# A change to a kernel

A Trainium2 kernel in raw Bass. Each change is traced through the code before it is run; then its result is given, and at the end why.

## The inputs

The reference program's inputs, by name, type and shape:

~~~text
x: float32 [12500, 64]
src: int32 [400000]
dst: int32 [400000]
edge_attr_32: float32 [400000, 32]
L0_gnn_W1: float32 [96, 64]
L0_gnn_b1: float32 [64]
L0_gnn_g1: float32 [64]
L0_gnn_be1: float32 [64]
L0_gnn_W2: float32 [64, 64]
L0_gnn_b2: float32 [64]
L0_gnn_Wu: float32 [128, 64]
L0_gnn_bu: float32 [64]
L0_gnn_gn: float32 [64]
L0_gnn_bn: float32 [64]
L1_gnn_W1: float32 [64, 256]
L1_gnn_b1: float32 [256]
L1_gnn_W2: float32 [256, 64]
L1_gnn_b2: float32 [64]
~~~

## The kernel

This version passes the check below. Parts that the changes do not touch are left out, as marked.

~~~python
import concourse.bass as bass
from concourse import mybir
from contextlib import ExitStack
def build_gnn(nc, x, src, dst, src_rows, dst_rows, dst_heads, head_cols, edge_pairs, edge_last, W1, b1, g1, be1, W2, b2, Wu, bu, gn, bn, M1, c1, M2, c2, out):
    f32, bf16, i32, i16 = mybir.dt.float32, mybir.dt.bfloat16, mybir.dt.int32, mybir.dt.int16
    ALU = mybir.AluOpType
    ACT = mybir.ActivationFunctionType
    X = mybir.AxisListType.X
    XY = mybir.AxisListType.XY
    EPS = 1e-5
    N, F = x.shape
    ED = edge_last.shape[1]
    BLOCKS, BC = src.shape[1], src.shape[2]
    EB = 128 * BC
    UN = 5
    ROUNDS = BLOCKS // UN
    WIN = 64
    WINDOWS = -(-N // WIN)
    H = M1.shape[1]
    HS = H // 128
    TP = max(t for t in range(1, 129) if N % t == 0)
    T = N // TP
    Q = 4
# ... lines 24 to 26 left out
    PAIRS = -(-BC // 2)
    E = BLOCKS * EB
    COLS = E // 128
    SLOTS = 64
    NT = -(-N // 128)
# ... lines 32 to 36 left out
    KC = COLS // 125
    KP = COLS // CHUNKS
    GP = 8
    GPS = 64 // GP
    GW = 128
# ... lines 42 to 45 left out
    with ctx:
        def sb(name, shape, dt=f32):
            return ctx.enter_context(nc.sbuf_tensor(name, shape, dt))
        def region(name, size):
            left = [sb(name, [128, size // 4]), 0]
            def view(shape, dt=f32):
                count = 1
                for n in shape[1:]:
                    count *= n
                words = (count * (2 if dt == bf16 else 4) + 3) // 4
                part = left[0][0:shape[0], left[1]:left[1] + words]
                left[1] += words
                assert left[1] <= size // 4, (name, left[1] * 4, size)
                if dt != f32:
                    part = part.bitcast(dt)[:, 0:count]
                if len(shape) > 2:
                    names = "abcd"[:len(shape) - 1]
                    part = part.rearrange(f"p ({' '.join(names)}) -> p {' '.join(names)}",
                                          **{k: n for k, n in zip(names[:-1], shape[1:-1])})
                return part
            def again(keep=0):
                left[1] = keep // 4
            return view, again
        def sem(name):
            return ctx.enter_context(nc.semaphore(name))
        ptab = nc.dram_tensor("layer0_rows", (N, F), f32, kind="Internal").ap()
# ... lines 72 to 75 left out
        src_all = sb("src_all", [128, BLOCKS, BC], i16)
        rel_all = sb("rel_all", [128, BLOCKS, BC], bf16)
        base_int = sb("base_int", [1, BLOCKS], i32)
# ... lines 79 to 104 left out
        ident = sb("ident", [128, 128])
        winf = sb("winf", [128, WIN], bf16)
# ... lines 107 to 111 left out
        gat = sb("gat", [128, UN, BC, F])
        oh = sb("oh", [128, UN, BC, WIN])
        st = sb("st", [128, UN, 3, BC])
        XB = T * F * 4
        UPD = XB + 5 * CH * F * 4 + 2 * Q * TP * 4
        SETUP = UPD + Q * F * 4
        CNT = 2 * GW * T * 2
        L1B = CNT + 3 * F * 4 + 2 * GP * (128 + 2 * T) * 2
        view, again = region("node_buffers", max(SETUP + 4 * (COLS + 1) + 2 * COLS + 2 + 3 * 4 * KP + 1024, XB + 3 * HS * Q * TP * 4,
# ... lines 121 to 128 left out
        again(XB + 3 * CH * F * 4 + 2 * Q * TP * 4)
        upd = view([TP, CH, F])
        rest = view([TP, CH, F])
        again(XB)
        iot = view([128, 128], i32)
        wint = view([128, WIN], i32)
# ... lines 135 to 140 stand in the diff
        cnt = view([128, 2, GW * T], bf16)
        raw = view([128, 3 * F])
        ohl = view([128, 2, GP // 2, 128, 2], bf16)
        ohk = view([128, 2, GP // 2, 2 * T, 2], bf16)
        keyl = view([128, TILES, 64], bf16)
        keyh = view([128, TILES, 64], bf16)
        again(UPD)
        slot_test = [view([128, 16, SLOTS], bf16) for _ in range(2)]
        again(SETUP)
# ... lines 150 to 156 left out
        again(SETUP)
        eq23 = [view([128, COLS], bf16) for _ in range(2)]
        again(SETUP)
        hol = view([125, 2, HQ // 2, 128, 2], bf16)
        hoh = view([125, 2, HQ // 2, NT, 2], bf16)
        view, again = region("edge_buffers", max(3 * F * T * 2, 38400))
        dst_all = view([128, BLOCKS, BC], i32)
        heads = view([128, BLOCKS, BC], i32)
        src_raw = view([128, BLOCKS, BC], i32)
        b2part = view([1, 3, F], bf16)
        b2left = view([1, 2, F])
        again(2 * COLS * 4)
# ... lines 169 to 171 left out
        key_cnt = view([125, HEAD * KC], bf16)
        key_lo = view([125, HEAD * KC], bf16)
        key_hi = view([125, HEAD * KC], bf16)
        tcol = view([128, 1])
        carry = view([NT, NT])
# ... lines 177 to 183 stand in the diff
        again()
        hparts = view([TP, T, 3, F], bf16)
        ps = ctx.enter_context(nc.psum_tensor("ps", [128, 8, 512], f32))
        zp, tp, mp, ag = ([ps[:, 2 * k + i, :] for i in range(2)] for k in range(4))
        x_t = x.rearrange("(t p) f -> p t f", p=TP)
        out_t = out.rearrange("(t p) f -> p t f", p=TP)
        ptab_t = ptab.rearrange("(t p) f -> p t f", p=TP)
        xtab_t = xtab.rearrange("(t p) f -> p t f", p=TP)
        htab_t = htab.rearrange("(t p) f -> p t f", p=TP)
        def bcast(a, n):
            return a.unsqueeze(2).broadcast_to([a.shape[0], a.shape[1], n])
        def per_tile(a, n):
            return a.unsqueeze(1).broadcast_to([a.shape[0], n, a.shape[1]])
        NORM = 15
        def wait(eng, semaphore, value):
            if not isinstance(value, int) or value > 0:
                eng.wait_ge(semaphore, value)
        def repeated(eng, count, body, lead=1):
            for g in range(lead):
                body(g)
            with eng.Fori(lead, count) as g:
                body(g)
        turns = {}
        def wait_alone(eng, name):
            if name not in turns:
                turns[name] = sem(f"turns_of_{name}")
            eng.sem_inc(turns[name], 1)
        HALF = 6
        RSTD = 12
        def rstd_step(v, k, total, y, t):
            if k == 0:
                return v.tensor_scalar(total, total, 1.0 / F, EPS, ALU.mult, ALU.add)
            if k == 1:
                return v.tensor_scalar(t.bitcast(i32), total.bitcast(i32), 1, None, ALU.logical_shift_right)
            if k == 2:
                return v.tensor_scalar(y.bitcast(i32), t.bitcast(i32), -1.0, float(0x5F3759DF), ALU.mult, ALU.add)
# ... lines 220 to 223 left out
            return v.scalar_tensor_tensor(y, t, 1.5, y, ALU.add, ALU.mult)
        def rstd(v, total, y, t, step, base):
            for k in range(RSTD):
                if k:
                    v.wait_ge(step, base + k)
                rstd_step(v, k, total, y, t).then_inc(step, 1)
            v.wait_ge(step, base + RSTD)
# ... lines 231 to 276 left out
        with nc.Block() as block:
# ... lines 278 to 334 left out
            def _(pool):
                pool.iota(iot[:, :], [[1, 128]], base=0, channel_multiplier=-1).then_inc(s_iota, 1)
                pool.iota(wint[:, :], [[1, WIN]], base=0, channel_multiplier=0).then_inc(s_iota, 1)
# ... lines 338 to 374 left out
            def _(v):
# ... lines 376 to 451 left out
                def column_keys():
                    v.wait_ge(s_cnt, HEAD)
                    v.wait_ge(s_headk, 16)
                    v.tensor_copy(key_cnt[:, :], zp[1][0:125, 0:HEAD * KC]).then_inc(s_hk, 1)
                    for w in range(HEAD):
                        v.tensor_scalar(node[:, w, :], head_k[:, :], float(w), None, ALU.add).then_inc(s_hk, 1)
                    v.wait_ge(s_hk, 1 + HEAD)
                    v.tensor_scalar(node_hi[:, :, :], node[:, :, :], 1.0 / 128, -63.5 / 128, ALU.mult, ALU.add).then_inc(s_hk, 1)
                    v.wait_ge(s_hk, 2 + HEAD)
                    v.tensor_scalar(node_hi[:, :, :], node_hi[:, :, :], float(3 << 22), float(3 << 22),
                                    ALU.add, ALU.subtract).then_inc(s_hk, 1)
                    v.wait_ge(s_hk, 3 + HEAD)
                    v.scalar_tensor_tensor(key_lo[:, :].rearrange("p (w k) -> p w k", w=HEAD), node_hi[:, :, :], -128.0,
                                           node[:, :, :], ALU.mult, ALU.add).then_inc(s_hk, 1)
# ... lines 466 to 501 left out
                v.tensor_copy(deg[:, :], zp[0][:, 0:NT]).then_inc(s_deg, 1)
                v.wait_ge(s_deg, 1)
                v.tensor_reduce(worst[:, 4:5], deg[:, :], X, ALU.max).then_inc(s_test, 1)
                v.wait_ge(s_tot, 1)
                v.tensor_copy(tcol[0:NT, :], zp[1][0:NT, 0:1]).then_inc(s_deg, 1)
# ... lines 507 to 509 left out
                for k, least in ((1, HEAD), (3, WIN), (4, SLOTS + 1)):
                    v.tensor_scalar(worst[:, k:k + 1], worst[:, k:k + 1], 1.0 - least, None, ALU.add).then_inc(s_test, 1)
                v.wait_ge(s_test, 9)
                v.tensor_reduce(worst[:, 5:6], worst[:, 0:5], X, ALU.max).then_inc(s_test, 1)
                v.wait_ge(s_tot, 2)
                v.tensor_copy(off_i[:, :], ag[1][:, 0:NT]).then_inc(s_deg, 1)
                v.wait_ge(s_wt, 1)
                v.tensor_reduce(worst_row[:, :], ag[0][0:1, 0:128], X, ALU.max).then_inc(s_test, 1)
# ... lines 518 to 520 left out
                v.tensor_copy(gb[:, :, :], zp[0][:, 0:3 * F].rearrange("p (k f) -> p k f", k=3)).then_inc(s_dstep, 1)
            @block.scalar
            def _(a):
                def square(g):
                    wait(a, s_cen, 2 * g + 1)
                    a.activation(sqc[:, :, :], xc[:, :, :], ACT.Square).then_inc(s_sqd, 1)
# ... lines 527 to 530 left out
                def columns(g, q):
# ... lines 532 to 534 left out
                    a.activation(cols[:, q % 2, :], tp[q % 2][:, 0:Q * TP], ACT.Copy).then_inc(s_cp, 1)
                def table_rows(g, q):
                    wait(a, s_pr, BQ * g + q + 1)
                    wait(a, s_ps[q], 16 * g)
                    a.activation(prow[:, q * Q:(q + 1) * Q, :],
                                 mp[q % 2][0:TP, 0:Q * F].rearrange("p (t f) -> p t f", t=Q),
                                 ACT.Copy).then_inc(s_prc, 1)
                def step(g):
                    last = g - 1
                    for q in range(BQ):
                        if q == min(2, BQ - 1) and g < CHUNKS:
                            square(g)
                        if g > 0:
                            columns(last, q)
                            if q:
                                table_rows(last, q - 1)
                    if g > 0:
                        table_rows(last, BQ - 1)
                    if g < CHUNKS:
                        relu(g)
                    if g == 1:
                        a.wait_ge(s_srcl, 16)
                        a.activation(src_all[:, :, :], src_raw[:, :, :], ACT.Copy).then_inc(s_src, 1)
                a.wait_ge(s_const, 15)
                for g in range(CHUNKS + 1):
                    step(g)
            @block.tensor
            def _(pe):
# ... lines 563 to 565 left out
                def turn(g, q):
                    wait(pe, s_cp, BQ * g + max(q - 1, 0))
                    for t in range(Q):
                        mm = pe.transpose(tp[q % 2][:, t * TP:(t + 1) * TP], hpad[:, q * Q + t, :],
                                          ident[0:TP, 0:TP])
                    mm.then_inc(s_tr, 1)
                def column_counts(w):
                    pe.wait_ge(s_eq, w + 1)
                    for k in range(KC):
                        mm = pe.matmul(zp[1][0:125, w * KC + k:w * KC + k + 1], eqs[w % 4][:, k * 125:(k + 1) * 125],
                                       one_col[:, :], start=True, stop=True)
                    mm.then_inc(s_cnt, 1)
                def column_products(i):
                    last = HEAD * KC // HQ - 1
                    pe.wait_ge(s_hoh, 3 * i + 3)
                    for q in range(HQ):
                        mm = pe.matmul(zp[0][:, 0:NT], hol[:, i % 2, q // 2, :, q % 2], hoh[:, i % 2, q // 2, :, q % 2],
                                       start=(i == 0 and q == 0), stop=(i == last and q == HQ - 1))
                    mm.then_inc(s_hist, 1)
# ... lines 585 to 589 left out
                def chunk(g):
                    wait(pe, s_pad, g + 1)
                    turn(g, 0)
                    for q in range(BQ):
# ... lines 594 to 597 left out
                        pe.matmul(mp[q % 2][0:TP, 0:Q * F], ones[:, 0:TP], b1q[:, :, :].rearrange("o t f -> o (t f)"),
                                  start=True, stop=False)
                        for t in range(Q):
                            mm = pe.matmul(mp[q % 2][0:TP, t * F:(t + 1) * F], cols[F:2 * F, q % 2, t * TP:(t + 1) * TP],
                                           w1n[F:2 * F, :], start=False, stop=(t == Q - 1))
                        mm.then_inc(s_pr, 1)
# ... lines 604 to 611 left out
                pe.matmul(zp[1][0:NT, 0:1], deg[:, :], onesm[:, 0:1], start=True, stop=True).then_inc(s_tot, 1)
                pe.matmul(ag[1][:, 0:NT], tri[:, :], deg[:, :], start=True, stop=False)
                pe.matmul(zp[0][:, 0:3 * F], ones[:, :], rows[:, 2:5, :].rearrange("o k f -> o (k f)"),
                          start=True, stop=True).then_inc(s_bp, 1)
                pe.wait_ge(s_deg, 3)
                pe.matmul(ag[1][:, 0:NT], onesm[0:NT, :], carry[:, :], start=False, stop=True).then_inc(s_tot, 1)
                pe.wait_ge(s_test, 10)
                pe.transpose(ag[0][0:1, 0:128], worst[:, 5:6], ident[:, :]).then_inc(s_wt, 1)
        def gather(pool, table, n, j, done):
            for c in range(BC):
# ... lines 622 to 641 stand in the diff
                mm = pe.matmul(o[:, k * 128:(k + 1) * 128], hT[:, j, k * 128:(k + 1) * 128], w2d[:, :],
                               start=False, stop=(k == PAIRS - 1), skip_group_check=True)
            if BC % 2:
                k = BC // 2
# ... lines 646 to 654 stand in the diff
            return v.tensor_tensor(oh[:, j, :, :], per_tile(winf[:, :], BC), bcast(rel, WIN), ALU.is_equal)
        def block_of(t, n):
            return t[:, n, :] if isinstance(n, int) else t[:, bass.ds(n, 1), :].rearrange("p o c -> p (o c)")
        def load_edges(sp, n, j, done):
            def of(t):
                return t[n, :, :] if isinstance(n, int) else t[bass.ds(n, 1), :, :].rearrange("o k e -> (o k) e")
            sp.dma_start(ea[:, j, 0:(BC // 2) * 128], of(edge_pairs)).then_inc(done, 16)
# ... lines 662 to 686 stand in the diff
        g_ea = [sem(f"l0_edges_loaded{j}") for j in range(UN)]
        g_gat = [sem(f"rows_gathered{j}") for j in range(UN)]
        g_ep = sem("l0_edge_products")
        g_z = sem("l0_z_ready")
        g_sq = sem("l0_z_squared")
        g_red = sem("l0_squares_summed")
        g_ra = sem("l0_rstd_first_steps")
        g_rb = sem("l0_rstd_last_steps")
        g_n = sem("l0_z_normalised")
        g_t = sem("l0_z_transposed")
        g_h = sem("l0_hidden_ready")
        g_m = sem("l0_second_products")
        g_msg = sem("l0_messages_ready")
# ... lines 700 to 779 stand in the diff
                    if there(n):
                        wait(v, g_ra if k else g_red, n * HALF + k if k else n + 1)
                        rstd_step(v, k, st[:, s, 0, :], st[:, s, 1, :], st[:, s, 2, :]).then_inc(g_ra, 1)
                def last_step(k, s, n):
# ... lines 784 to 802 stand in the diff
                    if there(n3):
                        wait(v, g_sum, n3 + 1 - UN)
                        one_hot(v, s3, block_of(rel_all, n3)).then_inc(g_oh, 1)
                    last_step(2, s2, n2)
                    first_step(2, s1, n1)
# ... lines 808 to 831 stand in the diff
            x_done, x_idx, x_gat, x_rel = map(gsem, ("block_done", "index_ready", "rows_gathered", "window_steps"))
            x_oh, x_sum, x_add = map(gsem, ("one_hot_ready", "window_summed", "sums_added"))
            if layer == 0:
                x_ea, x_ep, x_z, x_sq, x_st = map(gsem, ("edges_loaded", "edge_products", "z_ready", "squared", "rstd_steps"))
                x_n, x_t, x_h, x_m, x_msg = map(gsem, ("normalised", "transposed", "hidden_ready", "second_products", "messages_ready"))
            x_dst = gsem("dst_loaded")
            def sync(sp):
                with sp.Fori(0, BLOCKS) as n:
                    sp.wait_ge(x_done, n + 1)
                    sp.dma_start(dst_n[:, :], block_of(dst, n)).then_inc(x_dst, 16)
                    if layer == 0:
                        load_edges(sp, n, 0, x_ea)
            def gpsimd(pool):
                with pool.Fori(0, BLOCKS) as n:
                    pool.wait_ge(x_idx, n + 1)
                    wait_alone(pool, "gpsimd")
                    gather(pool, table, n, 0, x_gat)
            def scalar(a):
                with a.Fori(0, BLOCKS) as n:
                    a.wait_ge(x_done, n + 1)
                    indices(a, n, 0).then_inc(x_idx, 1)
                    if layer == 0:
                        a.wait_ge(x_z, n + 1)
                        a.activation(sq[:, 0, :, :], gat[:, 0, :, :], ACT.Square).then_inc(x_sq, 1)
                        a.wait_ge(x_t, n + 1)
                        a.activation(hT[:, 0, :], tp[0][:, 0:PAIRS * 128], ACT.Silu,
                                     bias=gcol[:, 1:2], scale=gcol[:, 0:1]).then_inc(x_h, 1)
                        a.wait_ge(x_m, n + 1)
                        a.activation(msg[:, 0, :, :], mp[0][:, 0:BC * F].rearrange("p (c f) -> p c f", c=BC),
                                     ACT.Silu).then_inc(x_msg, 1)
            def tensor(pe):
                with pe.Fori(0, BLOCKS) as n:
                    if layer == 0:
                        pe.wait_ge(x_ea, 32 * n + 32)
                        pe.wait_ge(x_done, n + 1)
                        edge_products(pe, 0).then_inc(x_ep, 1)
# ... lines 868 to 870 left out
                        second_products(pe, 0).then_inc(x_m, 1)
                        pe.wait_ge(x_msg, n + 1)
                    else:
                        pe.wait_ge(x_gat, n * (16 * BC) + 16 * BC)
                    wait_alone(pe, "tensor")
                    with pe.Fori(0, WINDOWS) as w:
# ... lines 877 to 883 stand in the diff
                v.sem_inc(x_add, 1)
                with v.Fori(0, BLOCKS) as n:
                    v.wait_ge(x_dst, 16 * n + 16)
                    v.memset(wbase[:, :], 0.0).then_inc(x_rel, 1)
                    if layer == 0:
                        v.wait_ge(x_ep, n + 1)
                        v.wait_ge(x_gat, n * (16 * BC) + 16 * BC)
                        z = gat[:, 0, :, :]
                        v.tensor_tensor(z, zp[0][:, 0:BC * F].rearrange("p (c f) -> p c f", c=BC), z,
                                        ALU.add).then_inc(x_z, 1)
                        v.wait_ge(x_sq, n + 1)
                        v.tensor_reduce(st[:, 0, 0, :], sq[:, 0, :, :], X, ALU.add).then_inc(x_st, 1)
                        v.wait_ge(x_st, n * (RSTD + 1) + 1)
                        rstd(v, st[:, 0, 0, :], st[:, 0, 1, :], st[:, 0, 2, :], x_st, n * (RSTD + 1) + 1)
                        v.tensor_tensor(zn[:, 0, 0:BC, :], z, bcast(st[:, 0, 1, :], F), ALU.mult).then_inc(x_n, 1)
                    with v.Fori(0, WINDOWS) as w:
# ... lines 900 to 903 left out
                        v.wait_ge(x_sum, k + 1)
                        one_hot(v, 0, reln[:, :]).then_inc(x_oh, 1)
                        v.tensor_scalar(wbase[:, :], wbase[:, :], float(WIN), None, ALU.add).then_inc(x_rel, 1)
                        v.wait_ge(x_sum, k + 2)
                        v.wait_ge(x_add, k + 1)
                        to = cT[0:F, bass.ds(w * WIN, WIN)]
                        v.tensor_tensor(to, to, ag[0][0:F, 0:WIN], ALU.add).then_inc(x_add, 1)
# ... lines 911 to 934 left out
        general(0, ptab)
# ... lines 936 to 965 left out
        far = [t[:, :, :, :].rearrange("p j c f -> p (j c f)")[:, 1024:1024 + GB // 2 * BC] for t in (gat, oh)]
# ... lines 967 to 969 left out
        with nc.Block() as block:
# ... lines 971 to 1000 left out
            def _(pe):
                def update(g):
                    for q in range(BQ):
                        wait(pe, u_w, BQ * g + q + 1)
                        wait(pe, u_s, BQ * g + max(q - 1, 0))
                        for t in range(Q):
                            o = mp[q % 2][0:TP, t * F:(t + 1) * F]
                            pe.matmul(o, ones[:, 0:TP], rows[:, 1, :], start=True, stop=False)
                            mm = pe.matmul(o, cols[:, q % 2, t * TP:(t + 1) * TP], wu[:, :],
                                           start=False, stop=True)
                        mm.then_inc(u_u, 1)
                def turn_rows(g):
                    wait(pe, u_h, g + 1)
                    for q in range(BQ):
                        wait(pe, u_cp, BQ * g + max(q - 1, 0))
                        for t in range(Q):
                            mm = pe.transpose(tp[q % 2][0:F, t * TP:(t + 1) * TP], prow[:, q * Q + t, :],
                                              ident[0:TP, 0:TP])
                        mm.then_inc(u_t, 1)
                def turn_keys(c):
# ... lines 1021 to 1023 left out
                    for k in range(len(batches_of_tiles[c])):
                        for e, to in ((0, zp), (1, ag)):
                            for h in range(2):
                                mm = pe.matmul(to[k // 8][h * 64:(h + 1) * 64, k % 8 * 64:(k % 8 + 1) * 64],
                                               held(c)[:, k, :, e], identb[:, h:128:2], start=True, stop=True)
                    mm.then_inc(u_kt, 1)
                def step(g):
                    if g > 1:
                        turn_keys(g - 2)
                    update(g)
                    if g > 0:
                        turn_rows(g - 1)
# ... lines 1036 to 1041 left out
            def _(a):
                def silu(g):
                    for q in range(BQ):
                        wait(a, u_u, BQ * g + q + 1)
                        wait(a, u_c, 2 * g - 1)
                        a.activation(upd[:, q * Q:(q + 1) * Q, :],
                                     mp[q % 2][0:TP, 0:Q * F].rearrange("p (t f) -> p t f", t=Q),
                                     ACT.Silu).then_inc(u_s, 1)
                def square(g, k):
                    wait(a, u_c, 2 * g + k + 1)
                    a.activation(sqc[:, :, :], xc[:, :, :], ACT.Square).then_inc(u_q, 1)
# ... lines 1053 to 1077 left out
                def step(g):
                    if g > 0:
                        square(g - 1, 0)
                    silu(g)
                    if g > 1:
                        middle_part(g - 2)
                    if g > 0:
                        square(g - 1, 1)
                        table_rows(g - 1)
                    if g > 1:
                        copy_keys(g - 2)
# ... lines 1089 to 1098 left out
            def _(v):
                def mean_of(of, base):
                    v.tensor_reduce(stat[:, 0, :], of, X, ALU.add).then_inc(u_v, 1)
# ... lines 1102 to 1104 left out
                def scale(base, g, k):
                    v.wait_ge(u_q, 2 * g + k + 1)
                    v.tensor_reduce(stat[:, 2, :], sqc[:, :, :], X, ALU.add).then_inc(u_v, 1)
# ... lines 1108 to 1110 left out
                    v.tensor_tensor(xc[:, :, :], xc[:, :, :], bcast(stat[:, 3, :], F), ALU.mult).then_inc(u_v, 1)
# ... lines 1112 to 1116 left out
                def mask(c):
# ... lines 1118 to 1121 left out
                    v.tensor_tensor(test, iol[:, 0:SLOTS, 0].unsqueeze(1).broadcast_to([128, n, SLOTS]),
                                    bcast(deg[:, tiles], SLOTS), ALU.is_lt).then_inc(u_low1, 1)
# ... lines 1124 to 1126 left out
                def chunk(g):
# ... lines 1128 to 1132 left out
                    v.tensor_tensor(xc[:, :, :], upd[:, :, :], bcast(stat[:, 1, :], F), ALU.subtract).then_inc(u_c, 1)
# ... lines 1134 to 1140 left out
                    v.tensor_tensor(xc[:, :, :], xc[:, :, :], per_tile(gb[0:TP, 1, :], CH), ALU.add).then_inc(u_x, 1)
                    wait(v, u_x, 3 * g + 2)
                    v.tensor_tensor(xg, xg, xc[:, :, :], ALU.add).then_inc(u_x, 1)
                    wait(v, u_x, 3 * g + 3)
                    mean_of(xg, second)
                    v.tensor_tensor(xc[:, :, :], xg, bcast(stat[:, 1, :], F), ALU.subtract).then_inc(u_c, 1)
                    scale(second, g, 1)
                v.wait_ge(u_dst, 32)
                for k in range(2):
                    v.tensor_scalar(far[k], far[k].bitcast(i32), float(T0 * 128), float(WIN), ALU.is_ge, ALU.mult).then_inc(u_far, 1)
                for k in range(2):
                    rel = rel_all[:, k * (GB // 2):(k + 1) * (GB // 2), :]
                    v.wait_ge(u_far, k + 1)
                    v.tensor_tensor(rel, rel, far[k].rearrange("p (n c) -> p n c", c=BC), ALU.add).then_inc(u_far, 1)
# ... lines 1155 to 1173 left out
        L0_ROWS = ROUNDS * 16 * BC
        k_oh = sem("l1_one_hot_ready")
        k_sum = sem("l1_window_summed")
        k_add = sem("l1_sums_added")
# ... lines 1178 to 1185 left out
        built = [ps[:, 2 * k:2 * k + 2, 0:4 * T] for k in range(2)]
        wide = ps[:, 4, 0:3 * F]
        turned = ps[0:F, 5, 0:GW]
        agl = [ps[:, 6 + k, :] for k in range(2)]
# ... lines 1190 to 1196 left out
        def two(body):
# ... lines 1198 to 1201 left out
        def tiles(eng, body):
            repeated(eng, ITER - 1, two(body))
            two(body)(ITER - 1)
# ... lines 1205 to 1208 left out
        with nc.Block() as block:
            @block.gpsimd
            def _(pool):
                def step(r, j):
                    n = r * UN + j
                    wait(pool, k_idx, n + 1)
                    wait(pool, k_sum, n - UN + 1)
                    wait_alone(pool, "gpsimd")
                    gather(pool, htab, n, j, g_gat[j])
                def both(r):
                    for j in range(UN):
                        step(r, j)
# ... lines 1221 to 1223 left out
            def _(a):
                def index(r, j):
                    n = r * UN + j
                    wait(a, k_sum, n - UN + 1)
# ... lines 1228 to 1248 left out
                    raw_sums(TILES - 1)
            @block.tensor
            def _(pe):
                def sums(r, j):
                    n = r * UN + j
# ... lines 1254 to 1260 stand in the diff
                        wait(pe, d_raw, d)
                    for t in range(lo, hi):
                        mm = pe.matmul(wide, cnt[0:TP, s, t:t + (GW - 1) * T + 1:T],
                                       hparts[:, t, :, :].rearrange("p k f -> p (k f)"), start=(t == 0), stop=(t == T - 1))
                    if hi == T:
                        mm.then_inc(d_sum, 1)
                def turn(d):
                    wait(pe, d_raw, d + 1)
                    wait(pe, d_add, d)
                    for k in range(3):
                        mm = pe.matmul(turned, raw[:, k * F:(k + 1) * F], ident[:, :], start=(k == 0), stop=(k == 2))
                    mm.then_inc(d_turn, 1)
                def pairs(d, ch):
# ... lines 1274 to 1276 left out
                    for i in range(4):
                        k = (ch % 2) * 4 + i
                        mm = pe.matmul(built[ch % 2][:, i // 2, (i % 2) * 2 * T:(i % 2 + 1) * 2 * T],
                                       ohl[:, ch // 2 % 2, k // 2, :, k % 2], ohk[:, ch // 2 % 2, k // 2, :, k % 2],
                                       start=True, stop=True)
                    mm.then_inc(d_use, 1)
# ... lines 1283 to 1298 left out
            def _(v):
                def hots(r, j):
                    n = r * UN + j
                    wait(v, k_sum, n + 1 - UN)
                    one_hot(v, j, block_of(rel_all, n)).then_inc(k_oh, 1)
                def add_block(r, j, groups):
                    n = r * UN + j
# ... lines 1306 to 1312 stand in the diff
                    wait(v, d_add, d)
                    at = (T0 + d) * 128
                    to = cT[0:F, at:at + GW] if isinstance(d, int) else cT[0:F, bass.ds(at, GW)]
                    v.tensor_tensor(to, to, turned, ALU.add).then_inc(d_add, 1)
                def spread(keys, d, g, n):
# ... lines 1318 to 1356 left out
        hp = [[ps[:, HS * k + h, 0:Q * TP] for h in range(HS)] for k in range(HB)]
        op = [ps[0:TP, HS * HB + k, 0:Q * F] for k in range(2)]
# ... lines 1359 to 1364 left out
        with nc.Block() as block:
# ... lines 1366 to 1373 left out
            def _(pe):
                def second(q, b):
                    wait(pe, e_r, HS * b + HS)
                    wait(pe, e_x, b + 1 - slot_back(q, 2))
                    for t in range(Q):
                        for h in range(HS):
                            mm = pe.matmul(op[q % 2][:, t * F:(t + 1) * F], hid[:, q % HB, h, t * TP:(t + 1) * TP],
                                           m2[:, h, :], start=(h == 0), stop=(h == HS - 1))
                    mm.then_inc(e_o, 1)
# ... lines 1383 to 1403 left out
            def _(v):
                def chunk(g):
                    for q, b in batches(g):
                        xb = xs[:, bass.ds(b * Q, Q), :]
                        wait(v, e_ld[q], g * 16 + 16)
                        v.tensor_tensor(xb, xb, per_tile(gb[0:TP, 2, :], Q), ALU.add).then_inc(e_c, 1)
                        wait(v, e_c, b + 1)
                        wait(v, e_o, b + 1)
                        v.tensor_tensor(xb, xb, op[q % 2].rearrange("p (t f) -> p t f", t=Q), ALU.add).then_inc(e_x, 1)
# ... lines 1413 to 1421 left out
BLOCK_COLUMNS = 5
INPUTS = ["x", "src", "dst", "src_rows", "dst_rows", "dst_heads", "head_cols", "edge_pairs", "edge_last", "L0_gnn_W1", "L0_gnn_b1", "L0_gnn_g1", "L0_gnn_be1", "L0_gnn_W2", "L0_gnn_b2",
          "L0_gnn_Wu", "L0_gnn_bu", "L0_gnn_gn", "L0_gnn_bn", "L1_gnn_W1", "L1_gnn_b1", "L1_gnn_W2", "L1_gnn_b2"]
def kernel(x, src, dst, edge_attr_32, **weights):
# ... lines 1426 to 1429 left out
    edges = 128 * BLOCK_COLUMNS
# ... lines 1431 to 1455 left out
~~~

## The check

Each version is built for the chip and then run in the instruction-level simulator with its race detector on. The run must end, and the outputs must be finite and agree with the reference within bounds. A version can fail by a data race, a semaphore race, a deadlock, NaN or inf, wrong values, a read of memory that it has not written, or a refusal by the build. The simulator fills memory that was never written with NaN and refuses most reads of bytes that still belong to an earlier tile.

## Change 1, to the kernel above

~~~diff
--- before.py
+++ after.py
@@ -135,6 +135,8 @@
         iol_i = view([128, 256], i32)
         ioh_i = view([128, 4 * T], i32)
         again(XB)
+        zn = view([128, UN, 2 * PAIRS, F])
+        again(XB)
         HB = 3
         hid = view([128, HB, HS, Q * TP])
         again()
@@ -177,7 +179,6 @@
         again()
         ea = view([2 * ED, UN, PAIRS * 128])
         zb = view([128, UN, BC, F])
-        zn = view([128, 2, 2 * PAIRS, F])
         sq = view([128, 2, BC, F])
         hT = view([128, UN, PAIRS * 128])
         msg = view([128, UN, BC, F])
@@ -622,20 +623,22 @@
                 pool.indirect_dma_start(
                     out=gat[:, j, c, :], out_offset=None, in_=table[:, :],
                     in_offset=bass.IndirectOffsetOnAxis(ap=idx[:, j, c:c + 1], axis=0)).then_inc(done, 16)
-        def edge_products(pe, j):
+        def edge_products(pe, j, o=None):
+            o = zp[0] if o is None else o
             for k in range(PAIRS):
                 two = 2 * k + 1 < BC
-                mm = pe.matmul(zp[j % 2][:, 2 * k * F:(2 * k + 1 + two) * F],
+                mm = pe.matmul(o[:, 2 * k * F:(2 * k + 1 + two) * F],
                                ea[0:(1 + two) * ED, j, k * 128:(k + 1) * 128],
                                w1e[0:(1 + two) * ED, 0:(1 + two) * F], start=True, stop=True)
             return mm
-        def transposes(pe, j):
+        def transposes(pe, j, o=None):
+            o = tp[0] if o is None else o
             for k in range(PAIRS):
-                mm = pe.transpose(tp[j % 2][:, k * 128:(k + 1) * 128],
-                                  zn[:, j % 2, 2 * k:2 * k + 2, :].rearrange("p c f -> p (c f)"), ident[:, :])
+                mm = pe.transpose(o[:, k * 128:(k + 1) * 128],
+                                  zn[:, j, 2 * k:2 * k + 2, :].rearrange("p c f -> p (c f)"), ident[:, :])
             return mm
-        def second_products(pe, j):
-            o = mp[j % 2]
+        def second_products(pe, j, o=None):
+            o = mp[0] if o is None else o
             pe.matmul(o[:, 0:BC * F], ones_b[:, :], b2rep[:, :, :].rearrange("o c f -> o (c f)"),
                       start=True, stop=False, skip_group_check=True)
             for k in range(BC // 2):
@@ -646,9 +649,9 @@
                 mm = pe.matmul(o[:, k * 128:k * 128 + F], hT[0:F, j, k * 128:(k + 1) * 128],
                                w2d[0:F, 0:F], start=False, stop=True, skip_group_check=True)
             return mm
-        def window_sums(pe, j, rows_of, to=ag):
+        def window_sums(pe, j, rows_of, to):
             for c in range(BC):
-                mm = pe.matmul(to[j % 2][0:F, 0:WIN], rows_of[:, c, :], oh[:, j, c, :],
+                mm = pe.matmul(to[0:F, 0:WIN], rows_of[:, c, :], oh[:, j, c, :],
                                start=(c == 0), stop=(c == BC - 1))
             return mm
         def one_hot(v, j, rel):
@@ -662,25 +665,29 @@
             sp.dma_start(ea[0:ED, j, (BC // 2) * 128:], of(edge_last)).then_inc(done, 16)
         def indices(a, n, j):
             return a.activation(idx[:, j, :], block_of(src_all, n), ACT.Copy)
-        def add_sums(v, n, j, of=ag):
+        def add_sums(v, n, of):
             b = v.value_load(base_int[0:1, bass.ds(n, 1)], min_val=0, max_val=N)
             to = cT[0:F, bass.ds(b, WIN)]
-            return v.tensor_tensor(to, to, of[j % 2][0:F, 0:WIN], ALU.add)
+            return v.tensor_tensor(to, to, of[0:F, 0:WIN], ALU.add)
         def before(j):
             return 1 if j == 0 else 2
-        def lagged(r, j, lag):
-            r2, j2 = r + (j - lag) // UN, (j - lag) % UN
-            return r2, j2, r2 * UN + j2
+        DB = 2 * UN
+        def lagged(e, j, lag):
+            return (j - lag) % UN, e * DB + j - lag
+        def rows_before(e, j):
+            return 2 * e + j // UN
         def there(n):
             return not isinstance(n, int) or 0 <= n < BLOCKS
-        def rounds(eng, step, lag, lead=1):
-            for j in range(lead * UN):
-                step(j // UN, j % UN)
-            with eng.Fori(lead, ROUNDS - 1) as r:
-                for j in range(UN):
-                    step(r, j)
-            for j in range(UN + lag):
-                step(ROUNDS - 1, j)
+        def rounds(eng, step, lag, lead=2):
+            whole = BLOCKS // DB
+            for e in range(lead):
+                for j in range(DB):
+                    step(e, j)
+            with eng.Fori(lead, whole) as e:
+                for j in range(DB):
+                    step(e, j)
+            for j in range(BLOCKS - whole * DB + lag):
+                step(whole, j)
         def flagged(eng):
             return eng.value_load(flag[0:1, 0:1], min_val=0, max_val=1)
         g_idx = sem("l0_index_ready")
@@ -700,80 +707,87 @@
         g_oh = sem("l0_one_hot_ready")
         g_sum = sem("l0_window_summed")
         g_add = sem("l0_sums_added")
+        RED, RSTD1, RSTD2, TURN, HID, SECOND, MSG, HOT, WSUM, WADD = 1, 2, 3, 5, 6, 7, 8, 8, 10, 11
+        EARLY = 1
         with nc.Block() as block:
             @block.sync
             def _(sp):
-                def step(r, j):
-                    n = r * UN + j
-                    wait(sp, g_ep, n - UN + 1)
-                    load_edges(sp, n, j, g_ea[j])
+                def step(e, j):
+                    s, n = lagged(e, j, 0)
+                    if there(n):
+                        wait(sp, g_ep, n - UN + 1)
+                        load_edges(sp, n, s, g_ea[s])
                 with sp.If(flagged(sp) == 0):
-                    rounds(sp, step, 0)
+                    rounds(sp, step, 0, lead=1)
             @block.gpsimd
             def _(pool):
-                def step(r, j):
-                    n = r * UN + j
-                    wait(pool, g_idx, n + 1)
-                    wait(pool, g_z, n - UN + 1)
-                    wait_alone(pool, "gpsimd")
-                    gather(pool, ptab, n, j, g_gat[j])
+                def step(e, j):
+                    s, n = lagged(e, j, 0)
+                    if there(n):
+                        wait(pool, g_idx, n + 1)
+                        wait(pool, g_z, n - UN + 1)
+                        wait_alone(pool, "gpsimd")
+                        gather(pool, ptab, n, s, g_gat[s])
                 with pool.If(flagged(pool) == 0):
-                    rounds(pool, step, 0)
+                    rounds(pool, step, 0, lead=1)
             @block.tensor
             def _(pe):
-                def step(r, j):
-                    _, s, n = lagged(r, j, 3)
+                def edges(e, j):
+                    s, n = lagged(e, j, 0)
+                    if there(n):
+                        wait(pe, g_ea[s], rows_before(e, j) * 32 + 32)
+                        wait(pe, g_z, n + 1 - 2)
+                        edge_products(pe, s, zp[j % 2]).then_inc(g_ep, 1)
+                def step(e, j):
+                    s, n = lagged(e, j, TURN)
                     if there(n):
                         wait(pe, g_n, n + 1)
-                        wait(pe, g_h, n + 1 - before(s))
-                        transposes(pe, s).then_inc(g_t, 1)
-                    _, s, n = lagged(r, j, 4)
+                        wait(pe, g_h, n + 1 - 2)
+                        transposes(pe, s, tp[(j - TURN) % 2]).then_inc(g_t, 1)
+                    s, n = lagged(e, j, SECOND)
                     if there(n):
                         wait(pe, g_h, n + 1)
-                        wait(pe, g_msg, n + 1 - before(s))
-                        second_products(pe, s).then_inc(g_m, 1)
-                    q, s, n = lagged(r, j, -1)
-                    if there(n):
-                        wait(pe, g_ea[s], q * 32 + 32)
-                        wait(pe, g_z, n + 1 - before(s))
-                        edge_products(pe, s).then_inc(g_ep, 1)
-                    _, s, n = lagged(r, j, 5)
+                        wait(pe, g_msg, n + 1 - 2)
+                        second_products(pe, s, mp[(j - SECOND) % 2]).then_inc(g_m, 1)
+                    edges(e, j + EARLY)
+                    s, n = lagged(e, j, WSUM)
                     if there(n):
                         wait(pe, g_msg, n + 1)
                         wait(pe, g_oh, n + 1)
-                        wait(pe, g_add, n + 1 - before(s))
-                        window_sums(pe, s, msg[:, s, :, :]).then_inc(g_sum, 1)
+                        wait(pe, g_add, n + 1 - 2)
+                        window_sums(pe, s, msg[:, s, :, :], ag[(j - WSUM) % 2]).then_inc(g_sum, 1)
                 pe.wait_ge(s_zero, 1)
                 with pe.If(flagged(pe) == 0):
-                    pe.wait_ge(g_ea[0], 32)
-                    edge_products(pe, 0).then_inc(g_ep, 1)
-                    rounds(pe, step, 5, lead=2)
+                    for j in range(EARLY):
+                        edges(0, j)
+                    rounds(pe, step, WSUM)
             @block.scalar
             def _(a):
-                def step(r, j):
-                    _, s, n = lagged(r, j, 0)
+                def step(e, j):
+                    s, n = lagged(e, j, 0)
                     if there(n):
                         wait(a, g_z, n + 1)
-                        wait(a, g_red, n + 1 - before(s))
-                        a.activation(sq[:, s % 2, :, :], zb[:, s, :, :], ACT.Square).then_inc(g_sq, 1)
+                        wait(a, g_red, n + 1 - 2)
+                        a.activation(sq[:, j % 2, :, :], zb[:, s, :, :], ACT.Square).then_inc(g_sq, 1)
                         if there(n + UN):
                             indices(a, n + UN, s).then_inc(g_idx, 1)
-                    _, s, n = lagged(r, j, 3)
+                    s, n = lagged(e, j, HID)
                     if there(n):
                         wait(a, g_t, n + 1)
                         wait(a, g_m, n + 1 - UN)
-                        a.activation(hT[:, s, :], tp[s % 2][:, 0:PAIRS * 128], ACT.Silu,
+                        a.activation(hT[:, s, :], tp[(j - HID) % 2][:, 0:PAIRS * 128], ACT.Silu,
                                      bias=gcol[:, 1:2], scale=gcol[:, 0:1]).then_inc(g_h, 1)
-                    _, s, n = lagged(r, j, 4)
+                    s, n = lagged(e, j, MSG)
                     if there(n):
                         wait(a, g_m, n + 1)
                         wait(a, g_sum, n + 1 - UN)
-                        a.activation(msg[:, s, :, :], mp[s % 2][:, 0:BC * F].rearrange("p (c f) -> p c f", c=BC),
+                        a.activation(msg[:, s, :, :],
+                                     mp[(j - MSG) % 2][:, 0:BC * F].rearrange("p (c f) -> p c f", c=BC),
                                      ACT.Silu).then_inc(g_msg, 1)
                 with a.If(flagged(a) == 0):
                     for j in range(UN):
                         indices(a, j, j).then_inc(g_idx, 1)
-                    rounds(a, step, 4, lead=2)
+                    rounds(a, step, MSG)
             @block.vector
             def _(v):
                 def first_step(k, s, n):
@@ -784,19 +798,20 @@
                     if there(n):
                         wait(v, g_rb if k else g_ra, n * HALF + (k if k else HALF))
                         rstd_step(v, HALF + k, st[:, s, 0, :], st[:, s, 1, :], st[:, s, 2, :]).then_inc(g_rb, 1)
-                def step(r, j):
-                    q, s, n = lagged(r, j, 0)
-                    _, s1, n1 = lagged(r, j, 1)
-                    _, s2, n2 = lagged(r, j, 2)
-                    _, s3, n3 = lagged(r, j, 3)
-                    _, s6, n6 = lagged(r, j, 6)
+                def step(e, j):
+                    s, n = lagged(e, j, 0)
+                    sr, nr = lagged(e, j, RED)
+                    s1, n1 = lagged(e, j, RSTD1)
+                    s2, n2 = lagged(e, j, RSTD2)
+                    s3, n3 = lagged(e, j, HOT)
+                    s6, n6 = lagged(e, j, WADD)
                     last_step(0, s2, n2)
                     first_step(0, s1, n1)
                     if there(n):
                         wait(v, g_ep, n + 1)
-                        wait(v, g_gat[s], q * (16 * BC) + 16 * BC)
+                        wait(v, g_gat[s], rows_before(e, j) * (16 * BC) + 16 * BC)
                         wait(v, g_n, n + 1 - UN)
-                        v.tensor_tensor(zb[:, s, :, :], zp[s % 2][:, 0:BC * F].rearrange("p (c f) -> p c f", c=BC),
+                        v.tensor_tensor(zb[:, s, :, :], zp[j % 2][:, 0:BC * F].rearrange("p (c f) -> p c f", c=BC),
                                         gat[:, s, :, :], ALU.add).then_inc(g_z, 1)
                     last_step(1, s2, n2)
                     first_step(1, s1, n1)
@@ -808,24 +823,24 @@
                     if there(n6):
                         wait(v, g_sum, n6 + 1)
                         wait(v, g_add, n6)
-                        add_sums(v, n6, s6).then_inc(g_add, 1)
+                        add_sums(v, n6, ag[(j - WADD) % 2]).then_inc(g_add, 1)
                     last_step(3, s2, n2)
                     first_step(3, s1, n1)
-                    if there(n):
-                        wait(v, g_sq, n + 1)
-                        v.tensor_reduce(st[:, s, 0, :], sq[:, s % 2, :, :], X, ALU.add).then_inc(g_red, 1)
+                    if there(nr):
+                        wait(v, g_sq, nr + 1)
+                        v.tensor_reduce(st[:, sr, 0, :], sq[:, (j - RED) % 2, :, :], X, ALU.add).then_inc(g_red, 1)
                     for k in range(4, HALF):
                         last_step(k, s2, n2)
                         first_step(k, s1, n1)
                     if there(n2):
                         wait(v, g_rb, n2 * HALF + HALF)
-                        wait(v, g_t, n2 + 1 - before(s2))
-                        v.tensor_tensor(zn[:, s2 % 2, 0:BC, :], zb[:, s2, :, :], bcast(st[:, s2, 1, :], F),
+                        wait(v, g_t, n2 + 1 - UN)
+                        v.tensor_tensor(zn[:, s2, 0:BC, :], zb[:, s2, :, :], bcast(st[:, s2, 1, :], F),
                                         ALU.mult).then_inc(g_n, 1)
                 v.memset(zn[:, :, :, :], 0.0).then_inc(s_zero, 1)
                 v.wait_ge(s_zero, 1)
                 with v.If(flagged(v) == 0):
-                    rounds(v, step, 6, lead=2)
+                    rounds(v, step, WADD)
         def general(layer, table):
             def gsem(name):
                 return sem(f"general{layer}_{name}")
@@ -877,7 +892,7 @@
                         k = n * WINDOWS + w
                         pe.wait_ge(x_oh, k + 1)
                         pe.wait_ge(x_add, k + 1)
-                        window_sums(pe, 0, msg[:, 0, :, :] if layer == 0 else gat[:, 0, :, :]).then_inc(x_sum, 1)
+                        window_sums(pe, 0, msg[:, 0, :, :] if layer == 0 else gat[:, 0, :, :], ag[0]).then_inc(x_sum, 1)
             def vector(v):
                 v.sem_inc(x_done, 1)
                 v.sem_inc(x_sum, 1)
@@ -1254,7 +1269,7 @@
                     wait(pe, g_gat[j], r * (16 * BC) + L0_ROWS + 16 * BC)
                     wait(pe, k_oh, n + 1)
                     wait(pe, k_add, n + 1 - before(j))
-                    window_sums(pe, j, gat[:, j, :, :], agl).then_inc(k_sum, 1)
+                    window_sums(pe, j, gat[:, j, :, :], agl[j % 2]).then_inc(k_sum, 1)
                 def product(d, s, lo, hi):
                     if lo == 0:
                         wait(pe, d_copy, (d + 1) * CHS)
@@ -1306,7 +1321,7 @@
                     wait(v, k_sum, n + 1)
                     wait(v, k_add, n)
                     wait(v, d_add, groups)
-                    add_sums(v, n, j, agl).then_inc(k_add, 1)
+                    add_sums(v, n, agl[j % 2]).then_inc(k_add, 1)
                 def add_tile(d, blocks):
                     wait(v, d_turn, d + 1)
                     wait(v, k_add, blocks)
~~~

### Trace

1. Hunks in order.
- `zn` becomes `[128, UN, 2*PAIRS, F]` and is placed at `again(XB)` in node_buffers. The two-slot `zn` leaves edge_buffers.
- `edge_products`, `transposes`, `second_products`, `window_sums` and `add_sums` take the PSUM bank as an argument. `zn` is now indexed by slot `j`.
- `lagged`, `rows_before` and `rounds` work in groups of `DB` = 10 blocks, and `rounds` runs a tail of `BLOCKS - whole*DB + lag` steps.
- New lags: RED 1, RSTD1 2, RSTD2 3, TURN 5, HID 6, SECOND 7, MSG 8, HOT 8, WSUM 10, WADD 11. Edge products run one block early.
- sync, pool, PE, ACT and V steps are rewritten with the same g_ semaphores. `before(s)` becomes 2, and the `zn` guard becomes `n2 + 1 - UN`.
- `general` and layer 1 pass `ag[0]` and `agl[j % 2]`.

2. Sizes. BC = 5 and PAIRS = 3. F = 64 is read from `k*128` pairing with `2*k*F`. The new `zn` takes 5·6·64·4 = 7680 bytes, and `XB` onward must hold it. `cnt` at the same origin is 512·T bytes, so for any T ≥ 15 the view's assert holds. edge_buffers loses 3072 bytes of views. No SBUF total grows.

3. Does `rounds` run past the last block? In the Fori, `there(n)` is true for a symbolic n. At e = whole-1, j = 9, PE calls `edges(e, 10)`, which names block 10·whole. ACT calls `indices(a, n + UN, s)` for up to 10·whole+4. If BLOCKS were a multiple of 10, PE would wait for an edge load that never comes. So BLOCKS must leave a remainder of 5.

4. What is BLOCKS? `KC = COLS // 125` with views of 125 partitions suggests COLS = 5·BLOCKS is a multiple of 125, so BLOCKS would be a multiple of 25. The line giving it is left out. The region size gives evidence: `dst_all`, `heads` and `src_raw` take 12·COLS bytes, `b2part` 384 and `b2left` 512. With COLS = 3125 that is 38396, just under the constant 38400. That gives BLOCKS = 625, whole = 62, remainder 5. The last loop trip then names block 620 for edges and at most 624 for indices, and both exist. This is an inference, but a tight one.

5. Tail. PE runs j = 0..14 at e = 62. Window sums reach block 620+14-10 = 624. V runs j = 0..15, and adds reach 624. ACT runs j = 0..12, and messages reach 624. sync and pool run j = 0..4, blocks 620..624. With integer n, `there` drops n > 624. Nothing is missed or repeated, so each `g_gat[s]` ends at 125·80 = 10000 = `L0_ROWS`.

6. Head. With lead 2, WADD reaches n = 10·1+1-11 = 0 at e = 1, j = 1; at e = 1, j = 0 it is -1 and skipped. The Fori starts at e = 2 where the smallest n is 9. sync and pool with lead 1 start their loop at n = 10. `rows_before(e, 10)` = 2e+2 for block 10e+10, slot 0, which matches the earlier loads of that slot.

7. PSUM parity. DB is even, so `j % 2`, `(j-5) % 2` and the rest equal n's parity in every trip.
- zp: PE writes block n after `g_z` ≥ n-1, so block n-2 has been read.
- tp: `g_h` ≥ n-1 closes the ACT read of n-2.
- mp: `g_msg` ≥ n-1 does the same.
- ag: `g_add` ≥ n-1.

The Trainium skill's PSUM page says two engines on one bank and quadrant at once raise a collision. Here reader and writer of one bank are always separated by a completion count, and neighbouring blocks use different banks.

8. SBUF slots.
- `zn[s]`: V waits `g_t` ≥ n-4, so block n-5 has been transposed. PE waits `g_n` ≥ n+1.
- `sq[j%2]`: ACT waits `g_red` ≥ n-1, so block n-2 is reduced. V reads `(j - RED) % 2` for n-1 after `g_sq` ≥ n.
- `hT` is closed by `g_m` ≥ n-4, `msg` by `g_sum` ≥ n-4, and `oh` by `g_sum` ≥ n3+1-UN.
- `idx[s]`: ACT rewrites it after `g_z` ≥ n+1, which V reached only after the full `g_gat` count.

9. Same-engine hazards on V, where the Trainium skill's Vector page warns that DRAIN does not make a read after write safe. The reduce of block n-1 rewrites `st[sr]`, last read by the `zn` multiply of n-6. V waited `g_n` ≥ n-4 in the same step, covering block n-5. In the tail, at block 624's reduce, the last such wait was `g_n` ≥ 620, covering 619 = 624-5. `first_step(0)` waits `g_red` ≥ n1+1, `last_step(0)` waits `g_ra` ≥ 6n+6, and the multiply waits `g_rb` ≥ 6n+6. `zb` read by the multiply is covered through `g_sq`, which ACT raised after `g_z`.

10. Can in-order queues deadlock? Take step t.
- V needs edge products of t (PE step t-1), square of t-1 (ACT t-1), window sum of t-11 (PE t-1) and transpose of t-8 (PE t-3).
- PE needs `zn` of t-5 (V t-2), hT of t-7 (ACT t-1), msg of t-9 (ACT t-1), z of t-1 (V t-1), msg and one-hot of t-10 (ACT t-2, V t-2) and add of t-12 (V t-1).
- ACT needs z of t (V step t), transpose of t-6 and product of t-8 (PE t-1).

V step t needs nothing of ACT step t, so the graph runs forward. Pool needs indices of t from ACT t-5 and z of t-5. sync needs products of t-5. No cycle.

11. Loads. Each `g_ea[s]` gets 32 per block, and the next load of that slot waits `g_ep` ≥ n-4. So the two DMAs of one count are done before the next ones start, and no partial count can fill a wait.

12. Overlay of `zn`. Printed views at XB are `iot`, `wint`, `iol_i`, `ioh_i` (setup scratch), `cnt`, `hid` and the chunk buffers of the setup and update blocks. `memset(zn)` comes inside a new `nc.Block`. The row stores of the setup block must have landed before `ptab` is gathered; the waiting lines are left out. Whether an unprinted view in XB..XB+7680 survives layer 0 cannot be seen. The existing overlays there suggest scratch. The pad column 5 is zeroed in all five slots, and PE waits `s_zero`.

13. Call sites. All printed callers of `window_sums` and `add_sums` pass the bank. `general` uses defaults `zp[0]`, `tp[0]`, `mp[0]`, the banks it reads. Layer 1 keeps `before(j)` with `agl[j % 2]`, unchanged. A left-out user of `lagged` or `rounds` is not visible. `value_load` calls rise from 26 to 46 on V; the Trainium skill does not say a limit.

14. Weighing. The riskiest new access is the edge product one block beyond each group; it is closed by the remainder of 5 if BLOCKS = 625. Next is `zn` over node_buffers, backed by the block boundary and the `g_t` wait. No printed line yields a fault, so a pass is forecast, with residual risk in a block count divisible by 10 and in the overlay.

Verdict before the run: it passes the check (chance of passing: 80 in 100).

### Result

The version passed the check. It also gave the right result on a Trainium2 chip.

## Why change 1 passed

A near version failed with a data race:

~~~text
PsumBankConflict: PSUM bank conflict (core 0): DVE READ(ps) and the earlier PE WRITE(ps) both use PSUM bank 6, partitions 0-31, and nothing orders them: the earlier instruction is PE instruction #738 and engine DVE is only synchronized with PE instructions through #708.
Prior Instruction I-2486 :  PE Matmult out=[dt.float32@ps_set+3200:[[4096, 64], [1, 64]]] in=[dt.float32@oh_set+896:[[1600, 128], [1, 64]], dt.float32@edge_buffers_set+6976:[[9600, 128], [1, 64]]] start_tensor_calc=False stop_tensor_calc=True tile_size=(128, 64) tile_position=(0, 0)  update:S[l0_window_summed]++1
[cut]
~~~

From that version to this one (the hunks that bear on the fault; 3 others are left out):

~~~diff
--- before.py
+++ after.py
@@ -187,6 +187,4 @@
         ps = ctx.enter_context(nc.psum_tensor("ps", [128, 8, 512], f32))
         zp, tp, mp, ag = ([ps[:, 2 * k + i, :] for i in range(2)] for k in range(4))
-        zp3 = [ps[:, k, :] for k in (0, 1, 7)]
-        ag5 = [ps[:, 6, k * WIN:(k + 1) * WIN] for k in range(UN)]
         x_t = x.rearrange("(t p) f -> p t f", p=TP)
         out_t = out.rearrange("(t p) f -> p t f", p=TP)
@@ -715,6 +708,6 @@
         g_sum = sem("l0_window_summed")
         g_add = sem("l0_sums_added")
-        RED, RSTD1, RSTD2, TURN, HID, SECOND, MSG, HOT, WSUM, WADD = 1, 2, 3, 5, 6, 7, 8, 8, 10, 12
-        EARLY = 2
+        RED, RSTD1, RSTD2, TURN, HID, SECOND, MSG, HOT, WSUM, WADD = 1, 2, 3, 5, 6, 7, 8, 8, 10, 11
+        EARLY = 1
         with nc.Block() as block:
             @block.sync
@@ -762,6 +755,6 @@
                         wait(pe, g_msg, n + 1)
                         wait(pe, g_oh, n + 1)
-                        wait(pe, g_add, n + 1 - UN)
-                        window_sums(pe, s, msg[:, s, :, :], ag5[s]).then_inc(g_sum, 1)
+                        wait(pe, g_add, n + 1 - 2)
+                        window_sums(pe, s, msg[:, s, :, :], ag[(j - WSUM) % 2]).then_inc(g_sum, 1)
                 pe.wait_ge(s_zero, 1)
                 with pe.If(flagged(pe) == 0):
@@ -831,5 +824,5 @@
                         wait(v, g_sum, n6 + 1)
                         wait(v, g_add, n6)
-                        add_sums(v, n6, ag5[s6]).then_inc(g_add, 1)
+                        add_sums(v, n6, ag[(j - WADD) % 2]).then_inc(g_add, 1)
                     last_step(3, s2, n2)
                     first_step(3, s1, n1)
~~~

The easiest place to break is PSUM banks 6 and 7, where PE writes window sums while DVE adds earlier ones. Here `ag[(j - WSUM) % 2]` puts neighbouring blocks in different banks. `wait(pe, g_add, n + 1 - 2)` holds the write of block n until block n-2, the last user of that bank, has been added. DVE in turn waits `g_sum` ≥ n6 + 1.

The near version packed five results into one bank with `ag5 = [ps[:, 6, k * WIN:(k + 1) * WIN] ...]` and waited only `g_add, n + 1 - UN`. That protects the 64 columns of a slot, not the bank. The PE write in the message starts at 3200 = 6·512 + 128, bank 6, slot 2. `oh_set+896` = 2·320 + 4·64 is also slot 2, last column c = 4. DVE was synchronised only through PE #708, the write is #738. DVE was likely reading another slot, the sum of an earlier block. The message does not print the DVE operand.

The rule comes from the message and the Trainium skill's PSUM page: two engines must be ordered per bank and quadrant, whatever the columns. Layer 0 before the change had `ag[j % 2]` with `before(s)`. This version passed the simulator and was right on the chip; the near version on a chip is not run.

The trace in hindsight. The forecast was right. Step 7 decided it: the two-bank parity and "`g_add` ≥ n-1" are what the near version lacked, though it gave `ag` only one short line.

Step 13 is false: "`value_load` calls rise from 26 to 46 on V". Those are step counts (10+5+11 and 20+10+16). Sum loads built through `there(n6)` go from 4+5+11 = 20 to 9+10+16 = 35, plus one flag load each time.

Step 2 is false where it puts `cnt` "at the same origin", and step 12 repeats it by listing `cnt` among the views at XB. The diff prints `again()` after `hid`, so `cnt` starts at byte 0 of node_buffers, and its 512·T bytes do not show for any T ≥ 15 that 7680 bytes fit from `XB`. The printed region size does: it is at least `SETUP + 4 * (COLS + 1)`, `SETUP` is above `XB`, and with COLS = 3125 the second term alone is 12504 bytes.

The other counts hold. Step 4 inferred BLOCKS = 625 from 38396 bytes; the message's row of 9600 words confirms the 38400-byte region, and the pass fits a remainder of 5. Steps 3, 5 and 9 lean on that inference. Step 12 rested on left-out lines for the `zn` overlay; the pass settles it for this input.

To carry over. When PSUM results are moved between banks or packed together and a wait is loosened, check that the wait covers the last access by the other engine to the whole bank, not only to the slot's columns.
